# A change to a kernel

A Trainium2 kernel in raw Bass. Each change is traced through the code before it is run; then its result is given, and at the end why.

## The inputs

From the reference program:

~~~python
kernel_name = 'mk_macaron_d1_jaxref_r4_aebc8a'
_drawn_inputs = setup_inputs
def setup_inputs(seed: int=0):
    np.random.seed(seed)
    _w = jnp.asarray
    def _L0_attn_setup():
        import jax, jax.numpy as jnp
        import numpy as np
        NUM_HEADS = 16
        LN_EPS = 1e-05
        FEAT_EPS = 0.0001
        key = jax.random.key(seed)
        ks = jax.random.split(key, 4)
        B, L, D = (2, 512, 256)
        scale = 0.02
        return {'x': jax.random.normal(ks[0], (B, L, D), dtype=jnp.float32), 'Wqkv': jax.random.normal(ks[1], (3 * D, D), dtype=jnp.float32) * scale, 'bqkv': jnp.zeros((3 * D,), dtype=jnp.float32), 'Wout': jax.random.normal(ks[2], (D, D), dtype=jnp.float32) * scale, 'bout': jnp.zeros((D,), dtype=jnp.float32), 'gamma': jnp.ones((D,), dtype=jnp.float32), 'beta': jnp.zeros((D,), dtype=jnp.float32)}
    _L0_attn_in = _L0_attn_setup()
    def _L0_ffn_setup():
        import jax, jax.numpy as jnp
        import numpy as np
        BLOCK = 16
        _GRID = jnp.array([0.0, 0.5, 1.0, 1.5, 2.0, 3.0, 4.0, 6.0], dtype=jnp.float32)
        _MID = jnp.array([0.25, 0.75, 1.25, 1.75, 2.5, 3.5, 5.0], dtype=jnp.float32)
        def fp4_quant_dequant(x):
            shape = x.shape
            xb = x.reshape(shape[:-1] + (shape[-1] // BLOCK, BLOCK))
            scale = jnp.max(jnp.abs(xb), axis=-1, keepdims=True) / 6.0
            scale = jnp.maximum(scale, jnp.float32(1e-12))
            xn = xb / scale
            idx = jnp.searchsorted(_MID, jnp.abs(xn))
            q = _GRID[idx] * jnp.sign(xn) * scale
            return q.reshape(shape)
        def fp4_linear(x, w):
            xq = fp4_quant_dequant(x)
            wq = fp4_quant_dequant(w)
            return jnp.einsum('bsk,nk->bsn', xq, wq)
        key = jax.random.key(seed)
        k1, k2, k3, k4 = jax.random.split(key, 4)
        H, I = (256, 704)
        x = jax.random.normal(k1, (4, 1024, H), dtype=jnp.float32)
        w_gate = jax.random.normal(k2, (I, H), dtype=jnp.float32) * 0.02
        w_up = jax.random.normal(k3, (I, H), dtype=jnp.float32) * 0.02
        w_down = jax.random.normal(k4, (H, I), dtype=jnp.float32) * 0.02
        return {'x': x, 'w_gate': w_gate, 'w_up': w_up, 'w_down': w_down}
    _L0_ffn_in = _L0_ffn_setup()
    _d = {'L0_attn_x': _L0_attn_in['x'], 'L0_attn_Wqkv': _L0_attn_in['Wqkv'], 'L0_attn_bqkv': _L0_attn_in['bqkv'], 'L0_attn_Wout': _L0_attn_in['Wout'], 'L0_attn_bout': _L0_attn_in['bout'], 'L0_attn_gamma': _L0_attn_in['gamma'], 'L0_attn_beta': _L0_attn_in['beta'], 'L0_ffn_w_gate': _L0_ffn_in['w_gate'], 'L0_ffn_w_up': _L0_ffn_in['w_up'], 'L0_ffn_w_down': _L0_ffn_in['w_down']}
    _x0 = _d['L0_attn_x']
    _d['L0_attn_x'] = jax.random.normal(jax.random.fold_in(jax.random.key(seed), 1), (16, 1024, 256), dtype=_x0.dtype)
    del _x0
    return _d
def setup_inputs(seed=0):
    import zlib
    import numpy as np
    out = dict(_drawn_inputs(seed))
    spreads = {'L0_attn_bqkv': (0.0, 0.1),
     'L0_attn_bout': (0.0, 0.1),
     'L0_attn_gamma': (1.0, 0.2),
     'L0_attn_beta': (0.0, 0.1)}
    factors = {'L0_ffn_w_gate': 3.281, 'L0_ffn_w_up': 3.259, 'L0_ffn_w_down': 3.286}
    for name, (base, spread) in spreads.items():
        noise = np.random.default_rng([zlib.crc32(name.encode()), seed]).standard_normal(out[name].shape)
        drawn = base * np.exp(spread * noise) if base else spread * noise
        out[name] = jnp.asarray(drawn.astype(out[name].dtype))
    for name, factor in factors.items():
        out[name] = (out[name] * factor).astype(out[name].dtype)
    return out
~~~

## The kernel

This version passes the check below. Parts that the changes do not touch are left out, as marked.

~~~python
from contextlib import ExitStack
from dataclasses import dataclass
from typing import Callable
import math
import concourse.bass as bass
from concourse import mybir
F32 = mybir.dt.float32
F16 = mybir.dt.float16
BF16 = mybir.dt.bfloat16
I16 = mybir.dt.int16
I32 = mybir.dt.int32
ALU = mybir.AluOpType
ACT = mybir.ActivationFunctionType
AXX = mybir.AxisListType.X
RMAX = bass.bass_isa.ReduceOp.max
P = 128
D = 256
DC = D // P
INNER = 704
SUB = P // 2
BLK = 16
XB = D // BLK
HB = INNER // BLK
HEADS, E = 16, 16
LN_EPS = 1e-5
FEAT_EPS = 1e-4
MIN_SCALE = 1e-12
EXP_MASK = 0x7F800000
HALF_MIN = 2.0 ** -14
TO_CODE = 1.5 * 2.0 ** 32
RPOW2_BITS = float((2 * 127 + 14) << 23)
WS = 2.0 ** 13
HL = 2 * INNER
HLC = HL // P
HIC = -(-INNER // P)
GU_SLICES = [(0, 512), (512, 1024), (1024, 2 * INNER)]
def blocks(ap):
    return ap.rearrange("p (b k) -> p b k", k=BLK)
def over_block(ap, n):
    return ap.unsqueeze(2).to_broadcast([ap.shape[0], n, BLK])
def column(ap, t):
    return ap[:, bass.ds(t, 1)]
def valid(t, n):
    return not isinstance(t, int) or 0 <= t < n
TURN = 8
ATTN_TURN = 4
def in_order(eng, step, first, end):
    for i in range(first, end):
        step(eng, i, i % 2)
def in_turns(eng, step, first, end, turn):
    with eng.Fori(first, end - turn + 1, turn) as i:
        for k in range(turn):
            step(eng, i + k, (first + k) % 2)
FIRST, DEPTH = 12, 6
def stages(eng, N, ffn_0, attn, ffn_1, ffn_ahead=6):
    first, ahead = FIRST, 4
    def loop_end(n_ahead, begin, turn):
        return begin + (N - n_ahead - begin) // turn * turn
    in_turns(eng, ffn_0, first, loop_end(ffn_ahead, first, TURN), TURN)
# ... lines 60 to 72 left out
def macaron(nc, x, wqkv, bqkv, wout, bout, gamma, beta, wg, wu, wd, out):
    B, L, _ = x.shape
    N = B * L // P
    CH = L // P
    x_t = x.rearrange("b (c p) d -> (b c) p d", p=P)
    out_t = out.rearrange("b (c p) d -> (b c) p d", p=P)
    with ExitStack() as whole:
        def sem(name):
            return whole.enter_context(nc.semaphore(name))
        def sbuf(name, shape, dt=F32, scope=whole):
            return scope.enter_context(nc.sbuf_tensor(name, shape, dt))
# ... lines 84 to 95 left out
        A = attention_constants(sbuf, N)
        area = (nc.sbuf_base + 31) // 32 * 32
        sbuf("stage_area", [P, (nc.sbuf_usable_end - nc.sbuf_base) // 4 - 16])
        def at(name, offset, shape, dt=F32):
            return nc.alloc_sbuf_tensor_at(name, shape, dt, offset=area + offset)
# ... lines 101 to 265 left out
def prepare_ffn(nc, sem, scratch, wg, wu, wd, wgu_hi, wgu_lo, wd_hi, wd_lo, unscale, ident, ident16, minus_half, eps, minus_one, offsets):
    COLS = DC * INNER
    NB = COLS // BLK
    RT = INNER // SUB
    GATE_UP, DOWN = (0, 1), 2
    PREPARED = 9
    with ExitStack() as scope:
        names = ("gate", "up", "down")
        taken = 0
        def sb(shape, dt=F32):
            nonlocal taken
            cols = math.prod(shape[1:]) * (1 if dt == F32 else 0.5)
            first, taken = taken, taken + -(-int(cols) // 8) * 8
            part = scratch[0:shape[0], first:first + int(cols)]
            return part if dt == F32 else part.bitcast(dt)
# ... lines 281 to 292 left out
        first_tile = scope.enter_context(nc.psum_tensor("ps_first_tile", [P, 3, 512]))
        ps = scope.enter_context(nc.psum_tensor("ps_prep", [P, 5, 1024], F16))
# ... lines 295 to 303 left out
        def load_gate_up(sp):
            for w, src in zip(GATE_UP, (wg, wu)):
                for kc in range(DC):
                    sp.dma_start(raw[w][kc * SUB:(kc + 1) * SUB].rearrange("p (t k) -> p t k", t=RT),
                                 src[:, kc * P:(kc + 1) * P].rearrange("(t p) k -> p t k", p=SUB)).then_inc(loaded[w], 16)
        def load_down(sp):
            sp.dma_start(raw[DOWN].rearrange("p (t k) -> p t k", t=DC), wd.rearrange("(t p) k -> p t k", p=P)).then_inc(loaded[DOWN], 16)
# ... lines 311 to 328 left out
        def mark(ins):
            nonlocal n_step
            n_step += 1
            ins.then_inc(step, 1)
        def then(dve, ins):
            mark(ins)
            dve.wait_ge(step, n_step)
        def scales(dve, w):
            if w == 0:
                dve.wait_ge(zeroed, PREPARED)
                dve.wait_ge(ident_done, 4)
            dve.wait_ge(loaded[w], 16 if w == DOWN else 16 * DC)
            then(dve, nc.vector.tensor_reduce(inv[w], blocks(raw[w]), AXX, ALU.max, apply_absolute_value=True))
            nc.vector.tensor_reduce(top[w // DOWN][:, w:w + 1], inv[w], AXX, ALU.max).then_inc(top_ready, 1)
            then(dve, nc.vector.tensor_scalar(scale[w], inv[w], 1.0 / (6.0 * HALF_MIN), MIN_SCALE / HALF_MIN, ALU.mult, ALU.max))
            nc.vector.reciprocal(inv[w], scale[w]).then_inc(inv_ready, 1)
        def quotients(pool, w):
            pool.wait_ge(inv_ready, w + 1)
            nc.gpsimd.tensor_tensor(blocks(raw[w]), blocks(raw[w]), over_block(inv[w], NB), ALU.mult).then_inc(y_ready, 1)
        def tops(dve, n):
            dve.wait_ge(top_turned, n + 1)
            most = gtop[:, n:n + 1]
            then(dve, nc.vector.tensor_reduce(most, ps_tops[n][0], AXX, ALU.max))
            then(dve, nc.vector.tensor_scalar(most, most, 1e-30, None, ALU.max))
            then(dve, nc.vector.tensor_scalar(most.bitcast(I32), most.bitcast(I32), EXP_MASK, None, ALU.bitwise_and))
            nc.vector.tensor_scalar(diag[n], ident[:, 0:4], most, None, ALU.mult).then_inc(diag_ready, 1)
        def powers(dve, first, end):
            at = slice(first, end)
            dve.wait_ge(pow_ready, first // DOWN + 1)
            then(dve, nc.vector.tensor_copy(pow2[:, at], ps_tops[first // DOWN][1][:, at]))
            then(dve, nc.vector.reciprocal(up2[:, at], pow2[:, at]))
            mark(nc.vector.tensor_scalar(up2[:, at], up2[:, at], WS, None, ALU.mult))
            if first == DOWN:
                then(dve, nc.vector.tensor_scalar(unscale[:, at], pow2[:, at], 1.0 / WS, 0.5 * HALF_MIN, ALU.mult, ALU.mult))
            else:
                then(dve, nc.vector.tensor_scalar(unscale[:, at], pow2[:, at], 1.0 / WS, None, ALU.mult))
        def values(dve, w):
            dve.wait_ge(odd_ready, w + 1)
            mark(nc.vector.tensor_scalar(q[w].bitcast(I16), odd[w].bitcast(I16), TO_CODE, TO_CODE, ALU.add, ALU.subtract))
            then(dve, nc.vector.tensor_scalar(scale[w], scale[w], up2[:, w:w + 1], None, ALU.mult))
            nc.vector.tensor_tensor(blocks(raw[w]), blocks(q[w]), over_block(scale[w], NB), ALU.mult).then_inc(val_ready, 1)
        def by_chunk(w):
            return raw[w].rearrange("p (c h) -> p c h", c=DC) if w == DOWN else raw[w]
        def upper(act, w):
            act.wait_ge(val_ready, w + 1)
            if w == DOWN:
                nc.scalar.activation(hi_down[:, :, 0:INNER], by_chunk(w), ACT.Copy)
                nc.scalar.activation(hi_down[:, :, INNER:], by_chunk(w)[:, :, 0:SUB], ACT.Copy).then_inc(hi_ready, 1)
            else:
                nc.scalar.activation(hi[w], raw[w], ACT.Copy).then_inc(hi_ready, 1)
        def lower(dve, w):
            dve.wait_ge(val_ready, w + 1)
            dve.wait_ge(hi_ready, w + 1)
            if w == DOWN:
                nc.vector.tensor_tensor(lo_down[:, :, 0:INNER], by_chunk(w), hi_down[:, :, 0:INNER], ALU.subtract).then_inc(lo_ready[w], 1)
            else:
                nc.vector.tensor_tensor(lo[w], raw[w], hi[w], ALU.subtract).then_inc(lo_ready[w], 1)
# ... lines 386 to 392 left out
        def turn_tops(pe, n):
            if n == 0:
                pe.wait_ge(ident_done, 4)
            pe.wait_ge(top_ready, DOWN + n)
            nc.tensor.transpose(ps_tops[n][0], top[n], ident[:]).then_inc(top_turned, 1)
        def all_powers(pe, n):
            pe.wait_ge(diag_ready, n + 1)
            nc.tensor.matmul(ps_tops[n][1], ones, diag[n], start=True, stop=True).then_inc(pow_ready, 1)
        def tensor_gate_up(pe):
            for s, (w, n, src, _) in enumerate(sets):
# ... lines 403 to 410 left out
                for j, a in enumerate(src):
                    last = nc.tensor.transpose(ps[:, s % 3, j * P:(j + 1) * P], a, ident16[:])
                last.then_inc(set_turned, 1)
            drained(pe)
        def turn_hi(sp):
            sp.wait_ge(hi_ready, DOWN + 1)
            for t in range(DC):
                at = slice(t * P, (t + 1) * P)
                sp.dma_start_transpose(wd_hi[:, 0:HIC, at], hi_down[:, t, :]).then_inc(turned, 16)
                sp.dma_start_transpose(wd_hi[:, HIC:HLC, at], hi_down[:, t, SUB:INNER]).then_inc(turned, 16)
        def turn_lo(sp):
            sp.wait_ge(lo_ready[DOWN], 1)
            for t in range(DC):
                sp.dma_start_transpose(wd_lo[:, :, t * P:(t + 1) * P], lo_down[:, t, :]).then_inc(turned, 16)
        def down_turned(eng):
            eng.wait_ge(turned, 3 * DC * 16)
        def rounds(act, w):
            if w == 0:
                act.wait_ge(zeroed, PREPARED)
            act.wait_ge(y_ready, w + 1)
            nc.scalar.activation(quarter[w], raw[w], ACT.Identity, bias=offsets[:, 0:1], scale=4.0 / HALF_MIN).then_inc(quarter_ready, 1)
            act.wait_ge(quarter_ready, w + 1)
            nc.scalar.activation(odd[w], quarter[w], ACT.Identity, bias=offsets[:, 1:2], scale=HALF_MIN / 4.0).then_inc(odd_ready, 1)
        def from_bank(s):
            return ps[:, s % 3, 0:len(sets[s][2]) * P].rearrange("p (t c j) -> p c t j", c=DC, j=SUB)
        def copies_hi(act):
            for s in range(4):
                act.wait_ge(set_turned, s + 1)
                nc.scalar.activation(sets[s][3], from_bank(s), ACT.Copy).then_inc(hi_copied, 1)
        def copies_lo(dve):
            for s in range(4, 8):
                dve.wait_ge(set_turned, s + 1)
                nc.vector.tensor_copy(sets[s][3], from_bank(s)).then_inc(lo_copied, 1)
        def drained(eng):
            eng.wait_ge(hi_copied, 4)
            eng.wait_ge(lo_copied, 4)
# ... lines 447 to 449 left out
FFN_SEMS = ("added", "neg_mean", "var", "var_eps", "rstd", "shift", "xn", "x_scale_hi", "x_scale_lo", "x_split", "turn", "xT_even", "xT_odd",
            "gate_done", "up_done", "silu", "h", "h_scale_hi", "h_unscale", "h_scale_lo", "h_split", "hT_even", "hT_odd",
            "down_done", "h_top", "h_pow2", "h_rpow2", "amax", "scale", "inv", "y", "quarter", "odd", "q")
X_AHEAD = 4
W = INNER + D
def ffn_places(**first):
    places, at = {}, 45696
    for name, size in (("h_unscale", 512), ("neg_mean", 4), ("var", 4), ("rstd", 4), ("shift", 4), ("scale", 4 * (W // BLK)), ("h_scale_hi", 2 * HB), ("h_scale_lo", 4 * HB), ("h_top", 4), ("h_pow2", 4), ("h_rpow2", 4)):
        size = -(-size // 32) * 32
        if name in ("h_unscale", "h_top"):
            places[name], at = at, at + size
        else:
            places[name], at = (at, at + size), at + 2 * size
    return places | first
FFN_PLACES = (ffn_places(hT=(0, 2816), h_hl=(5632, 8448), q=(11264, 13184), hx=(15104, 18944), y=22784, quarter=26624, odd=28544, silu=30464, xT=(33280, 34304),
# ... lines 465 to 467 left out
def ffn(nc, S, T, at, N, half, x_sb, x_t, out_t, wgu_hi, wgu_lo, wd_hi, wd_lo, unscale, minus_half, eps, minus_one, offsets,
        x_loaded, attn_added, stored):
    base, round_base = half * N, half * (N + X_AHEAD)
    with ExitStack() as scope:
        place = FFN_PLACES[half]
        def sb(name, shape, dt=F32):
            return at(f"ffn{half}_{name}", place[name], shape, dt)
        def pair(name, shape, dt=F32):
            return [at(f"ffn{half}_{name}{j}", place[name][j], shape, dt) for j in range(2)]
        def psum(name, shape, dt=F32):
            return scope.enter_context(nc.psum_tensor(f"ffn{half}_{name}", shape, dt))
# ... lines 479 to 506 left out
        def ready(eng, name, t, k=1, per=1):
            eng.wait_ge(S[name], (t + base) * per + k)
        def freed(eng, name, t, bufs, per=1):
            before = t + base - bufs + 1
            if not (isinstance(before, int) and before <= 0):
                eng.wait_ge(S[name], before * per)
        def turned(eng, name, t, par):
            eng.wait_ge(S[name + ("_even", "_odd")[par]], (t + base - par) * 8 + 16)
        def turned_before(eng, name, t, par):
            if not (isinstance(t + base, int) and t + base < 2):
                turned(eng, name, t - 2, par)
        def round_ready(eng, name, r):
            eng.wait_ge(S[name], r + X_AHEAD + round_base + 1)
        def round_freed(eng, name, r, bufs):
            before = r + X_AHEAD + round_base - bufs + 1
            if not (isinstance(before, int) and before <= 0):
                eng.wait_ge(S[name], before)
        def in_round(r):
            if not valid(r, N) and not valid(r + X_AHEAD, N):
                return None
            return slice(0 if valid(r, N) else INNER, W if valid(r + X_AHEAD, N) else INNER)
        def blocks_in(cols):
            return slice(cols.start // BLK, cols.stop // BLK)
        def load(sp, t):
            if not (isinstance(t, int) and t == 0):
                sp.wait_ge(x_loaded, t * 16)
                sp.sem_inc(S["turn"], 1)
            sp.dma_start(x_sb[:, t, :], x_t[t]).then_inc(x_loaded, 16)
        def sync_step(sp, i, par):
# ... lines 536 to 539 left out
            if valid(tx, N):
                ready(sp, "x_split", tx)
                sp.sem_inc(S["turn"], 1)
                freed(sp, "up_done", tx, 2)
                sp.sem_inc(S["turn"], 1)
                sp.dma_start_transpose(xT[par][:], x_hl[par][:]).then_inc(S["xT" + even_odd], 16)
            if valid(th, N):
                ready(sp, "h_split", th)
                sp.sem_inc(S["turn"], 1)
                freed(sp, "down_done", th, 2)
                sp.sem_inc(S["turn"], 1)
                sp.dma_start_transpose(hT[par][:], h_hl[par][:]).then_inc(S["hT" + even_odd], 16)
            if half == 1 and valid(to, N):
                ready(sp, "added", to)
                sp.sem_inc(S["turn"], 1)
# ... lines 555 to 637 left out
        def scalar_step(act, i, par):
# ... lines 639 to 649 left out
            if valid(tm, N):
                if half == 1 and isinstance(tm, int) and tm == 0:
                    for even_odd in ("_even", "_odd"):
                        act.wait_ge(T["xT" + even_odd], N * 8)
                if half == 0:
                    act.wait_ge(x_loaded, (tm + 1) * 16)
                else:
                    act.wait_ge(attn_added, tm + 1)
                freed(act, "shift", tm, 2)
                nc.scalar.activation(scaled_x[:], x_sb[:, tm, :], ACT.Copy, scale=-1.0 / (16.0 * D), accum_out=neg_mean[par][:]).then_inc(S["neg_mean"], 1)
            if valid(tm, N):
                ready(act, "neg_mean", tm)
                freed(act, "var_eps", tm, 2)
            if valid(ts, N):
                ready(act, "h_rpow2", ts)
                freed(act, "h_split", ts, 2)
                nc.scalar.activation(h_scale_hi[oth][:], scale[oth][:, 0:HB], ACT.Copy, scale=h_rpow2[oth][:]).then_inc(S["h_scale_hi"], 1)
                nc.scalar.activation(column(h_unscale, ts), h_pow2[oth][:], ACT.Copy, scale=unscale[:, 2:3]).then_inc(S["h_unscale"], 1)
            if valid(tm, N):
                nc.scalar.activation(squares[par][:], x_sb[:, tm, :], ACT.Square, bias=neg_mean[par][:], scale=1.0 / 16.0, accum_out=var[par][:]).then_inc(S["var"], 1)
            if valid(tn, N):
                if half == 1 and isinstance(tn, int) and tn < 2:
                    act.wait_ge(T["v_done"], N)
                    act.wait_ge(T["k_odd"], N + tn - 1)
                ready(act, "shift", tn)
                round_freed(act, "y", i + 1, 2)
            if back:
                round_ready(act, "quarter", i - 1)
                round_freed(act, "q", i - 1, 1)
                if half == 1 and isinstance(i, int) and i == 1 - X_AHEAD:
                    act.wait_ge(T["num_done"], N)
                nc.scalar.activation(odd[:, back], quarter[:, back], ACT.Identity, bias=offsets[:, 1:2], scale=HALF_MIN / 4.0).then_inc(S["odd"], 1)
            if valid(tn, N):
                nc.scalar.activation(hx[oth][:, INNER:], x_sb[:, tn, :], ACT.Identity, bias=shift[oth][:], scale=rstd[oth][:]).then_inc(S["xn"], 1)
        def tensor_step(pe, i, par):
            tg, td = i, i - 4
            if valid(tg, N):
                if half == 1 and isinstance(tg, int) and tg == 0:
                    pe.wait_ge(T["kv_first"], N)
                    pe.wait_ge(T["o_ready"], N)
                turned(pe, "xT", tg, par)
                freed(pe, "silu", tg, 2)
                freed(pe, "h", tg, 2)
                terms = [(c, wgu_hi, c % DC) for c in range(2 * DC)] + [(c, wgu_lo, c) for c in range(DC)]
                for s, (a, b) in enumerate(GU_SLICES):
                    for n, (c, w, k) in enumerate(terms):
                        last = nc.tensor.matmul(ps_gu[par][:, a:b], xT[par][:, c, :], w[:, k, a:b], start=(n == 0), stop=(n == len(terms) - 1))
                    if s == 1:
                        last.then_inc(S["gate_done"], 1)
                last.then_inc(S["up_done"], 1)
            if valid(td, N):
                if half == 1 and isinstance(td, int) and td == 0:
                    pe.wait_ge(T["z_gamma"], N)
                turned(pe, "hT", td, par)
                freed(pe, "added", td, 1)
                terms = [(c, wd_hi) for c in range(HLC)] + [(c, wd_lo) for c in range(HIC)]
                for n, (c, w) in enumerate(terms):
                    last = nc.tensor.matmul(ps_down[:, 0:D], hT[par][:, c, :], w[:, c, :], start=(n == 0), stop=(n == len(terms) - 1))
                last.then_inc(S["down_done"], 1)
        return Programs(sync_step, vector_step, gpsimd_step, scalar_step, tensor_step)
ATTN_SEMS = ("sums", "stats", "var", "rstd", "shift", "xn", "x_hi", "x_split", "turn", "xT_even", "xT_odd", "qk_done", "relu", "exp", "feat", "k_even", "k_odd",
             "q_feat", "q_rows", "v_done", "v_nat", "v_eo_even", "v_eo_odd", "kT_done", "k_nat", "scores_done", "masked", "kv_done", "kv_first", "kv_second",
             "mid", "before", "num_done", "den", "rden", "o_ready", "o_hi", "o_split", "oT_even", "oT_odd", "proj_done",
             "z_sums", "z_stats", "z_gamma", "x_beta", "consts", "w_turned")
PAIRS = P // (2 * E)
VW = E + 1
QT = 3 * DC
@dataclass
class Constants:
    w_hi: object
    w_lo: object
    unscale: object
    o_scale: object
    one: object
    rows: object
    causal: object
    diag: object
    even: object
    odd: object
    of_pair: object
# ... lines 730 to 736 left out
def attention_constants(sbuf, N):
    def sb(name, shape, dt=F32):
        return sbuf("attn_" + name, shape, dt)
    return Constants(sb("w_hi", [P, QT + DC, DC, P], F16), sb("w_lo", [P, QT + DC, DC, P], F16), sb("unscale", [P, 2]), sb("o_scale", [P, 3]), sb("one", [P, 1]),
                     sb("rows", [P, 3, D]), sb("causal", [P, SUB]), sb("diag", [P, DC, 2 * PAIRS]), sb("even", [P, 1]), sb("odd", [P, 1]),
                     sb("of_pair", [P, 2]), sb("of_pair_eps", [P, 2]), sb("eps2", [P, 2]), sb("own", [P, DC, PAIRS]), sb("ones3", [P, P], BF16), sb("bout3", [P, D], BF16),
                     sb("feat_eps", [P, 1]), sb("keep", [P, N]))
ATTN_PLACES = {"o": 8352, "oT": (1024, 2048), "o_hl": (9376, 4096), "mid": (5632, 6176), "before": (6720, 7264), "first": 7808, "second": 11264, "k_nat": 12352, "zg": 13376,
# ... lines 745 to 748 left out
def attention(nc, S, at, N, x_sb, A, ident, minus_half, eps, F, attn_added, set_up):
    unscale, o_scale, one, rows, causal, diag, even, odd, of_pair, of_pair_eps, eps2, own, ones3, bout3, feat_eps, keep = (
        A.unscale, A.o_scale, A.one, A.rows, A.causal, A.diag, A.even, A.odd, A.of_pair, A.of_pair_eps, A.eps2, A.own, A.ones3, A.bout3, A.feat_eps, A.keep)
    with ExitStack() as scope:
        def sb(name, shape, dt=F32):
            return at("attn_" + name, ATTN_PLACES[name], shape, dt)
        def pair(name, shape, dt=F32):
            return [at(f"attn_{name}{j}", ATTN_PLACES[name][j], shape, dt) for j in range(2)]
        def psum(name, shape, dt=F32):
            return scope.enter_context(nc.psum_tensor("attn_" + name, shape, dt))
# ... lines 759 to 766 left out
        q_feat = pair("q_feat", [P, DC, P])
        q_rows = pair("q_rows", [P, DC, 2, P])
        k_eo = pair("k_eo", [P, DC, 2, 2, SUB])
        k_nat = sb("k_nat", [P, D])
        v_nat = pair("v_nat", [P, 2, HEADS // 2, VW])
        v_eo = pair("v_eo", [P, 2, 2, HEADS // 2, VW])
# ... lines 773 to 775 left out
        before = pair("before", [P, DC, PAIRS, VW])
# ... lines 777 to 788 left out
        def ready(eng, name, t, k=1, per=1):
            eng.wait_ge(S[name], t * per + k)
        def freed(eng, name, t, bufs, per=1):
            before = t - bufs + 1
            if not (isinstance(before, int) and before <= 0):
                eng.wait_ge(S[name], before * per)
        def last_turned(eng, name):
            eng.wait_ge(F[name], N * 8)
        def half(s):
            return slice(s * SUB, (s + 1) * SUB)
        def quarter(u):
            return slice(u * SUB // 2, (u + 1) * SUB // 2)
        ps_kT, ps_v = ps_kT_first[:, 0:D], ps_v_second[:, 0:D]
        WIDE = DC * PAIRS * VW
        num = ps_num[:, :, 0:WIDE].rearrange("p g (h w) -> p g h w", w=VW)
        def half_state(s):
            return (ps_kT_first, ps_v_second)[s][:, D:D + WIDE]
        def by_head(ap):
            return ap.rearrange("p c k w -> p (c k) w")
        def own_head():
            return own[:].rearrange("p c k -> p (c k)").unsqueeze(2).to_broadcast([P, DC * PAIRS, VW])
        def placed(eng, t, par):
            eng.wait_ge(S[("v_eo_even", "v_eo_odd")[par]], (t - par) * 32 + 64)
        def turned(eng, name, t, par):
            eng.wait_ge(S[name + ("_even", "_odd")[par]], (t - par) * 8 + 16)
        def turned_before(eng, name, t, par):
            if not (isinstance(t, int) and t < 2):
                turned(eng, name, t - 2, par)
        def sync_step(sp, i, par):
            tx, tv, to, oth = i + 3, i + 1, i - 1, 1 - par
            even_odd = ("_even", "_odd")[oth]
            if valid(tv, N):
                ready(sp, "v_nat", tv)
                sp.sem_inc(S["turn"], 1)
                freed(sp, "num_done", tv, 2)
                sp.sem_inc(S["turn"], 1)
                for s in range(2):
                    for a in range(2):
                        sp.dma_start(v_eo[oth][half(a), s, a], v_nat[oth][half(s), a]).then_inc(S["v_eo" + even_odd], 16)
            if valid(to, N):
                ready(sp, "o_split", to)
                sp.sem_inc(S["turn"], 1)
                freed(sp, "proj_done", to, 2)
                sp.sem_inc(S["turn"], 1)
                sp.dma_start_transpose(oT[oth][:], o_hl[oth][:]).then_inc(S["oT" + even_odd], 16)
            if valid(tx, N):
                ready(sp, "x_split", tx)
                sp.sem_inc(S["turn"], 1)
                freed(sp, "v_done", tx, 2)
                sp.sem_inc(S["turn"], 1)
                sp.dma_start_transpose(xT[oth][:], x_hl[oth][:]).then_inc(S["xT" + even_odd], 16)
        def vector_step(dve, i, par):
            oth = 1 - par
            ts, tf, tm, tz, ta = i + 4, i + 1, i - 1, i - 3, i - 4
            if valid(ts, N):
                if isinstance(ts, int) and ts == 0:
                    dve.wait_ge(S["consts"], CONSTS)
# ... lines 846 to 855 left out
            if valid(tm, N):
                ready(dve, "scores_done", tm)
                nc.vector.tensor_tensor(scores[:].rearrange("p g c s j q -> p (g c s j) q"), ps_sc[:].rearrange("p g c s j q -> p (g c s j) q"),
                                        causal[:].unsqueeze(1).to_broadcast([P, 4 * PAIRS, SUB]), ALU.mult).then_inc(S["masked"], 1)
            if valid(tz, N):
                ready(dve, "z_sums", tz)
# ... lines 862 to 876 left out
                nc.vector.scalar_tensor_tensor(by_head(before[par][:]), by_head(mid[oth][:]), column(keep, i), by_head(second[:]), ALU.mult, ALU.add).then_inc(S["before"], 1)
# ... lines 878 to 896 left out
            if valid(i, N) and not (isinstance(i, int) and i == N - 1):
                ready(dve, "kv_done", i)
                freed(dve, "before", i, 1)
                nc.vector.scalar_tensor_tensor(by_head(second[:]), half_state(1).rearrange("p (h w) -> p h w", w=VW), column(keep, i + 1), own_head(), ALU.mult, ALU.mult).then_inc(S["kv_second"], 1)
            if valid(i, N):
                ready(dve, "kv_done", i)
                freed(dve, "mid", i, 1)
                if isinstance(i, int) and i == 0:
                    last_turned(dve, "hT_even")
                nc.vector.tensor_tensor(by_head(first[:]), half_state(0).rearrange("p (h w) -> p h w", w=VW), own_head(), ALU.mult).then_inc(S["kv_first"], 1)
        def gpsimd_step(pool, i, par):
            oth = 1 - par
            tn, tx, tm, to, tb, tz = i + 3, i + 2, i - 1, i - 2, i - 3, i - 3
            if isinstance(i, int) and i == -1:
                pool.wait_ge(F["q"], N + X_AHEAD)
                for j in range(2):
                    nc.gpsimd.memset(v_nat[j][:], 1.0).then_inc(set_up, 1)
                    nc.gpsimd.memset(v_eo[j][:], 0.0).then_inc(set_up, 1)
            if isinstance(i, int) and i == 1:
                last_turned(pool, "hT_even")
# ... lines 917 to 921 left out
                    nc.gpsimd.memset(x_hl[j][:, D - 1:D], 1.0)
                    nc.gpsimd.memset(x_hl[j][:, 2 * D - 1:], 0.0)
            if valid(i, N):
                ready(pool, "feat", i)
                freed(pool, "scores_done", i, 2)
                pool.sem_inc(S["turn"], 1)
                k = expo[par][:, DC:2 * DC, :].rearrange("p c (s t) -> p c s t", s=2)
                nc.gpsimd.tensor_scalar(k_eo[par][:, :, :, 0, :], k, FEAT_EPS, even[:], ALU.add, ALU.mult).then_inc(S["k_even"], 1)
                nc.gpsimd.tensor_scalar(k_eo[par][:, :, :, 1, :], k, FEAT_EPS, odd[:], ALU.add, ALU.mult).then_inc(S["k_odd"], 1)
            if valid(to, N):
                ready(pool, "o_hi", to)
                nc.gpsimd.tensor_tensor(o_hl[par][:, D:], o[:], o_hl[par][:, 0:D], ALU.subtract).then_inc(S["o_split"], 1)
            if valid(tm, N):
                ready(pool, "kv_first", tm)
                if not (isinstance(tm, int) and tm == 0):
                    pool.wait_ge(S["before"], tm)
                freed(pool, "num_done", tm, 2)
                nc.gpsimd.tensor_tensor(by_head(mid[oth][:]), by_head(before[oth][:]), by_head(first[:]), ALU.add).then_inc(S["mid"], 1)
            if valid(tx, N):
                ready(pool, "x_hi", tx)
                nc.gpsimd.tensor_tensor(x_hl[par][:, D:2 * D - 1], xn[:, 0:D - 1], x_hl[par][:, 0:D - 1], ALU.subtract).then_inc(S["x_split"], 1)
            both = slice(0 if valid(tn, N) else 1, 2 if valid(tz, N) else 1)
            if valid(tn, N):
                ready(pool, "stats", tn)
                freed(pool, "xn", tn, 2)
            if valid(tz, N):
                ready(pool, "z_stats", tz)
                if not (isinstance(tz, int) and tz < 2):
                    pool.wait_ge(attn_added, tz - 1)
            if valid(tn, N) or valid(tz, N):
                nc.gpsimd.tensor_tensor(rstd[oth][:, both], mv[oth][:].rearrange("p (s two) -> p s two", two=2)[:, both, 1], eps2[:, both], ALU.add).then_inc(S["var"], 1)
                pool.wait_ge(S["var"], i + 4)
                nc.gpsimd.tensor_tensor(rstd[oth][:, both], rstd[oth][:, both], minus_half[:, both], ALU.pow).then_inc(S["rstd"], 1)
            if valid(tn, N):
                pool.wait_ge(S["rstd"], i + 4)
                pool.sem_inc(S["turn"], 1)
                nc.gpsimd.tensor_scalar(shift[oth][:], mv[oth][:, 0:1], -1.0, rstd[oth][:, 0:1], ALU.mult, ALU.mult).then_inc(S["shift"], 1)
            if valid(tb, N):
                nc.gpsimd.tensor_tensor(x_sb[:, tb, :], x_sb[:, tb, :], rows[:, 2, :], ALU.add).then_inc(S["x_beta"], 1)
        def scalar_step(act, i, par):
            oth = 1 - par
            tn, tf, to = i + 3, i + 1, i - 2
            if valid(to, N):
                ready(act, "o_ready", to)
                turned_before(act, "oT", to, par)
                nc.scalar.activation(o_hl[par][:, 0:D], o[:], ACT.Copy).then_inc(S["o_hi"], 1)
            if valid(i, N):
                ready(act, "feat", i)
                freed(act, "num_done", i, 2)
                nc.scalar.activation(q_feat[par][:], expo[par][:, 0:DC, :], ACT.Identity, bias=feat_eps[:]).then_inc(S["q_feat"], 1)
                for j in range(2):
                    last = nc.scalar.activation(q_rows[par][:, :, j, :], expo[par][:, 0:DC, :], ACT.Identity, bias=of_pair_eps[:, j:j + 1], scale=of_pair[:, j:j + 1])
                last.then_inc(S["q_rows"], 1)
            if valid(tf, N):
                if isinstance(tf, int) and tf == 0:
                    act.wait_ge(S["consts"], CONSTS)
                    act.wait_ge(F["q"], N + X_AHEAD)
                ready(act, "qk_done", tf)
                freed(act, "q_feat", tf, 2)
                freed(act, "q_rows", tf, 2)
                freed(act, "k_odd", tf, 2)
                freed(act, "kT_done", tf, 2)
                nc.scalar.activation(expo[oth][:], ps_qk[:], ACT.Relu, bias=one[:], scale=unscale[:, 1:2]).then_inc(S["relu"], 1)
                if isinstance(tf, int) and tf == 0:
                    act.wait_ge(set_up, 4)
                ready(act, "v_done", tf)
                freed(act, "kv_done", tf, 2)
                if not (isinstance(tf, int) and tf < 2):
                    placed(act, tf - 2, oth)
                nc.scalar.activation(v_nat[oth][:].rearrange("p a j w -> p (a j) w")[:, :, 0:E], blocks(ps_v), ACT.Copy, scale=unscale[:, 0:1]).then_inc(S["v_nat"], 1)
                ready(act, "relu", tf)
                nc.scalar.activation(expo[oth][:], expo[oth][:], ACT.Exp, scale=-1.0).then_inc(S["exp"], 1)
            if valid(i, N):
                ready(act, "kT_done", i)
                freed(act, "kv_done", i, 1)
                if isinstance(i, int) and i == 0:
                    act.wait_ge(F["h_split"], N)
                nc.scalar.activation(k_nat[:], ps_kT, ACT.Identity, bias=feat_eps[:]).then_inc(S["k_nat"], 1)
            if valid(tn, N):
                ready(act, "shift", tn)
                freed(act, "x_split", tn, 1)
                nc.scalar.activation(xn[:], x_sb[:, tn, :], ACT.Identity, bias=shift[oth][:], scale=rstd[oth][:, 0:1]).then_inc(S["xn"], 1)
            if valid(tn, N):
                ready(act, "xn", tn)
                turned_before(act, "xT", tn, oth)
                nc.scalar.activation(x_hl[oth][:, 0:D - 1], xn[:, 0:D - 1], ACT.Copy).then_inc(S["x_hi"], 1)
        def three_terms(aT):
            return [(aT[:, c], w, c % DC) for c, w in [(c, A.w_hi) for c in range(2 * DC)] + [(c, A.w_lo) for c in range(DC)]]
        def tensor_step(pe, i, par):
            oth = 1 - par
            tf, tn, to = i + 1, i - 1, i - 2
            if valid(tf, N):
                if isinstance(tf, int) and tf == 0:
                    pe.wait_ge(S["consts"], CONSTS)
                    pe.wait_ge(S["w_turned"], 64)
                    pe.wait_ge(F["h"], N)
                turned(pe, "xT", tf, oth)
                freed(pe, "feat", tf, 1)
                terms = three_terms(xT[oth])
                for col in range(2 * DC):
                    for n, (aT, w, k) in enumerate(terms):
                        last = nc.tensor.matmul(ps_qk[:, col, :], w[:, col, k], aT, start=(n == 0), stop=(n == len(terms) - 1))
                last.then_inc(S["qk_done"], 1)
            if valid(i, N):
                ready(pe, "feat", i)
                freed(pe, "kv_first", i, 1)
                for c in range(DC):
                    last = nc.tensor.transpose(ps_kT[:, c * P:(c + 1) * P], expo[par][:, DC + c, :], ident[:])
                last.then_inc(S["kT_done"], 1)
            if valid(tf, N):
                if valid(i, N):
                    ready(pe, "v_nat", i)
                    if not (isinstance(i, int) and i == 0):
                        pe.wait_ge(S["kv_second"], i)
                for n, (aT, w, k) in enumerate(terms):
                    last = nc.tensor.matmul(ps_v.rearrange("p (t m) -> p t m", t=DC), aT, w[:, 2 * DC:QT, k], start=(n == 0), stop=(n == len(terms) - 1))
                last.then_inc(S["v_done"], 1)
            if valid(tn, N):
                if isinstance(tn, int) and tn == 0:
                    pe.wait_ge(F["y"], N + X_AHEAD)
                ready(pe, "mid", tn)
                if not (isinstance(tn, int) and tn == 0):
                    pe.wait_ge(S["before"], tn)
                ready(pe, "q_feat", tn)
                placed(pe, tn, oth)
                ready(pe, "masked", tn)
                freed(pe, "o_ready", tn, 1)
            if valid(i, N):
                ready(pe, "k_odd", i)
                ready(pe, "q_rows", i)
                freed(pe, "masked", i, 1)
            if valid(tn, N):
                for c in range(DC):
                    for r in range(PAIRS):
                        for u in range(4):
                            s, m = u // 2, u % 2
                            h = c * PAIRS + r % 2 * 2
                            nc.tensor.matmul(num[quarter(u), r // 2, h:h + 2, :], scores[:, r // 2, c, s, r % 2, quarter(m)], v_eo[oth][:, s, :, c * PAIRS + r, :],
                                             start=(c == 0 and r % 2 == 0), stop=False, skip_group_check=True)
                for c in range(DC):
                    for s, st in enumerate((before, mid)):
                        for g in range(2):
                            last = nc.tensor.matmul(num[half(s), g, c * PAIRS:(c + 1) * PAIRS, :], q_feat[oth][half(g), c, half(s)], st[oth][half(g), c],
                                                    start=False, stop=True, skip_group_check=True)
                last.then_inc(S["num_done"], 1)
            if valid(i, N):
                for c in range(DC):
                    for s in range(2):
                        for a in range(2):
                            for g in range(2):
                                last = nc.tensor.matmul(ps_sc[half(a), g, c, s], k_eo[par][half(g), c, s, a], q_rows[par][half(g), c, :, half(s)], start=True, stop=True)
                last.then_inc(S["scores_done"], 1)
            if valid(i, N):
                ready(pe, "k_nat", i)
                pe.sem_inc(S["turn"], 1)
                ready(pe, "v_nat", i + 1 if valid(tf, N) else i)
                if not valid(tf, N):
                    pe.wait_ge(S["kv_second"], N - 1)
                pe.sem_inc(S["turn"], 1)
                for c in range(DC):
                    for g in range(2):
                        for s in range(2):
                            j = c * PAIRS + g * 2
                            own_v = v_nat[par][half(s), :, j:j + 2, :].rearrange("p a j w -> p j a w")
                            last = nc.tensor.matmul(half_state(s)[half(g), c * PAIRS * VW:(c + 1) * PAIRS * VW].rearrange("p (j a w) -> p j a w", a=2, w=VW),
                                                    k_nat[half(s), c * P + g * SUB:c * P + (g + 1) * SUB], own_v, start=True, stop=True)
                last.then_inc(S["kv_done"], 1)
            if valid(to, N):
                if isinstance(to, int) and to == 0:
# ... lines 1091 to 1095 left out
                for n, (aT, w, k) in enumerate(terms):
                    last = nc.tensor.matmul(ps_z[:, 0:D].rearrange("p (t m) -> p t m", t=DC), aT, w[:, QT:, k], start=False, stop=(n == len(terms) - 1))
                last.then_inc(S["proj_done"], 1)
        return Programs(sync_step, vector_step, gpsimd_step, scalar_step, tensor_step)
CONSTS = 14
def prepare_attention(nc, sem, S, scratch, CH, wqkv, bqkv, wout, bout, gamma, beta, ident, top, all_powers_at, A):
    unscale, o_scale, rows, diag, of_pair, eps2, bout3, keep = A.unscale, A.o_scale, A.rows, A.diag, A.of_pair, A.eps2, A.bout3, A.keep
    taken = 0
    def sb(shape, dt=F32):
        nonlocal taken
        cols = math.prod(shape[1:]) * (1 if dt == F32 else 0.5)
        first, taken = taken, taken + -(-int(cols) // 8) * 8
        part = scratch[0:shape[0], first:first + int(cols)]
        return part if dt == F32 else part.bitcast(dt)
# ... lines 1110 to 1124 left out
    LOADS = 5 + 2 * DC + 2 * (HEADS // 2)
    parts = (slice(0, QT * D), slice(QT * D, (QT + DC) * D))
    def load(sp):
        sp.dma_start(raw[:, 0:2 * DC, :], wqkv[0:2 * D].rearrange("(t p) k -> p t k", p=P)).then_inc(loaded, 16)
        for n in range(DC):
            for g in range(2):
                sp.dma_start(raw[:, QT + n, g * P:(g + 1) * P].rearrange("p (c m) -> p c m", c=DC),
                             wout[n * P:(n + 1) * P].rearrange("p (c g m) -> p g c m", c=DC, g=2)[:, g]).then_inc(loaded, 16)
        sp.dma_start(bias_in[:, 0:2 * DC], bqkv[0:2 * D].rearrange("(t p) -> p t", p=P), allow_slow_non_contiguous=True).then_inc(loaded, 16)
    def load_v(sp, first, end):
        for j in range(first, end):
            pair_of = slice(2 * D + j * 2 * E, 2 * D + (j + 1) * 2 * E)
            sp.dma_start(raw[j * E:(j + 1) * E, 2 * DC:QT, :], wqkv[pair_of].rearrange("(a e) k -> e a k", a=2)).then_inc(loaded, 16)
            sp.dma_start(bias_in[j * E:(j + 1) * E, 2 * DC:QT], bqkv[pair_of].rearrange("(a e) -> e a", a=2), allow_slow_non_contiguous=True).then_inc(loaded, 16)
    def load_rows(sp):
        for j, v in enumerate((bout, gamma, beta)):
            sp.dma_start(rows[:, j, :], v.unsqueeze(0).to_broadcast([P, D])).then_inc(loaded, 16)
    def turn(sp, k):
        sp.wait_ge(split, 2)
        part, dst = ((hi, A.w_hi), (lo, A.w_lo))[k % 2]
        n = (QT + DC) // 2
        at = slice(k // 2 * n, (k // 2 + 1) * n)
        sp.dma_start_transpose(dst[:, at].rearrange("p t c m -> p (t c) m"), part[:, at.start * D:at.stop * D]).then_inc(S["w_turned"], 16)
    def turned(sp):
        sp.wait_ge(S["w_turned"], 64)
# ... lines 1150 to 1167 left out
    def masks(act):
        act.wait_ge(causal_ready, 1)
        for a in range(2):
            at = slice(a * SUB, (a + 1) * SUB)
            nc.scalar.activation(A.causal[at], causal_all[at, at], ACT.Copy).then_inc(done, 1)
    def centre(pool):
        pool.wait_ge(loaded, 16 * LOADS)
        nc.gpsimd.tensor_tensor(raw[:, 0:QT, 0:D - 1], raw[:, 0:QT, 0:D - 1], raw[:, 0:QT, D - 1:D].to_broadcast([P, QT, D - 1]), ALU.subtract).then_inc(centred, 1)
        pool.wait_ge(centred, 1)
        nc.gpsimd.tensor_scalar(raw[:, 0:2 * DC, D - 1], bias_in[:, 0:2 * DC], 1.0, None, ALU.add).then_inc(with_bias, 1)
        nc.gpsimd.tensor_scalar(raw[:, 2 * DC:QT, D - 1], bias_in[:, 2 * DC:QT], 0.0, None, ALU.add).then_inc(with_bias, 1)
    n_step = 0
    def mark(ins):
        nonlocal n_step
        n_step += 1
        ins.then_inc(step, 1)
    def then(dve, ins):
        mark(ins)
        dve.wait_ge(step, n_step)
    def tops(dve):
# ... lines 1188 to 1192 left out
        for w, at in enumerate(parts):
            last = nc.vector.tensor_reduce(top[:, w:w + 1], raw_all[:, at], AXX, ALU.max, apply_absolute_value=True)
        last.then_inc(top_ready, 1)
        dve.wait_ge(even_ready, 1)
        nc.vector.tensor_scalar(A.odd[:], A.even[:], -1.0, 1.0, ALU.mult, ALU.add).then_inc(done, 1)
# ... lines 1198 to 1200 left out
    def tops_made(pe):
        pe.wait_ge(top_ready, 1)
    def take_powers(dve):
        mark(nc.vector.tensor_copy(pow2, all_powers_at[:, 0:2]))
# ... lines 1205 to 1218 left out
    def upper(act):
        act.wait_ge(scaled, 1)
        for w, at in enumerate(parts):
            nc.scalar.activation(raw_all[:, at], raw_all[:, at], ACT.Copy, scale=up2[:, w:w + 1]).then_inc(in_units, 1)
            act.wait_ge(in_units, w + 1)
            nc.scalar.activation(hi[:, at], raw_all[:, at], ACT.Copy).then_inc(hi_ready, 1)
    def lower(pool):
        for w, at in enumerate(parts):
            pool.wait_ge(hi_ready, w + 1)
            nc.gpsimd.tensor_tensor(lo[:, at], raw_all[:, at], hi[:, at], ALU.subtract).then_inc(split, 1)
# ... lines 1229 to 1251 left out
_INS = ["L0_attn_x", "L0_attn_Wqkv", "L0_attn_bqkv", "L0_attn_Wout", "L0_attn_bout", "L0_attn_gamma", "L0_attn_beta",
        "L0_ffn_w_gate", "L0_ffn_w_up", "L0_ffn_w_down"]
def kernel(**inputs):
# ... lines 1255 to 1260 left out
    for name in _INS:
        a = _np.ascontiguousarray(inputs[name])
        arrays[f"in_{name}"] = a
        args.append(nc.dram_tensor(f"in_{name}", a.shape, _mybir.dt.from_np(a.dtype), kind="ExternalInput").ap())
    shape = arrays["in_L0_attn_x"].shape
    args.append(nc.dram_tensor("out", shape, _mybir.dt.float32, kind="ExternalOutput").ap())
# ... lines 1267 to 1270 left out
~~~

## The check

Each version is built for the chip and then run in the instruction-level simulator with its race detector on. The run must end, and the outputs must be finite and agree with the reference within bounds. A version can fail by a data race, a semaphore race, a deadlock, NaN or inf, wrong values, a read of memory that it has not written, or a refusal by the build. The simulator fills memory that was never written with NaN and refuses most reads of bytes that still belong to an earlier tile. The race detector takes semaphore waits and drains, with what follows from them, as order. Queue order serves between TensorE's matmuls and transposes, except in the row-tile case below; on another engine it does not order a compute instruction's write after an earlier compute instruction's read, whatever the distance. It also counts as data races, when nothing orders them, two engines on one PSUM bank and 32-partition quadrant, reads included; two matmuls from different row tiles of one tiling mode into one bank and quadrant; and two Pool instructions in which different Q7 cores both read or both write the same 16 partitions, the cores being counted from each operand's start partition. A wait on an engine's compute instruction covers its earlier compute instructions. Most reads of SBUF or PSUM bytes last written under another tensor's name are refused, padding included.

## Change 1, to the kernel above

~~~diff
--- before.py
+++ after.py
@@ -708,7 +708,7 @@
                 last.then_inc(S["down_done"], 1)
         return Programs(sync_step, vector_step, gpsimd_step, scalar_step, tensor_step)
 ATTN_SEMS = ("sums", "stats", "var", "rstd", "shift", "xn", "x_hi", "x_split", "turn", "xT_even", "xT_odd", "qk_done", "relu", "exp", "feat", "k_even", "k_odd",
-             "q_feat", "q_rows", "v_done", "v_nat", "v_eo_even", "v_eo_odd", "kT_done", "k_nat", "scores_done", "masked", "kv_done", "kv_first", "kv_second",
+             "q_feat", "q_rows", "v_done", "v_nat", "v_own", "v_eo_even", "v_eo_odd", "kT_done", "k_nat", "scores_done", "masked", "kv_done", "kv_first", "kv_second",
              "mid", "before", "num_done", "den", "rden", "o_ready", "o_hi", "o_split", "oT_even", "oT_odd", "proj_done",
              "z_sums", "z_stats", "z_gamma", "x_beta", "consts", "w_turned")
 PAIRS = P // (2 * E)
@@ -808,7 +808,7 @@
         def own_head():
             return own[:].rearrange("p c k -> p (c k)").unsqueeze(2).to_broadcast([P, DC * PAIRS, VW])
         def placed(eng, t, par):
-            eng.wait_ge(S[("v_eo_even", "v_eo_odd")[par]], (t - par) * 32 + 64)
+            eng.wait_ge(S[("v_eo_even", "v_eo_odd")[par]], (t - par) * 16 + 32)
         def turned(eng, name, t, par):
             eng.wait_ge(S[name + ("_even", "_odd")[par]], (t - par) * 8 + 16)
         def turned_before(eng, name, t, par):
@@ -822,9 +822,8 @@
                 sp.sem_inc(S["turn"], 1)
                 freed(sp, "num_done", tv, 2)
                 sp.sem_inc(S["turn"], 1)
-                for s in range(2):
-                    for a in range(2):
-                        sp.dma_start(v_eo[oth][half(a), s, a], v_nat[oth][half(s), a]).then_inc(S["v_eo" + even_odd], 16)
+                for a in range(2):
+                    sp.dma_start(v_eo[oth][half(a), 1 - a, a], v_nat[oth][half(1 - a), a]).then_inc(S["v_eo" + even_odd], 16)
             if valid(to, N):
                 ready(sp, "o_split", to)
                 sp.sem_inc(S["turn"], 1)
@@ -997,6 +996,12 @@
                 if isinstance(i, int) and i == 0:
                     act.wait_ge(F["h_split"], N)
                 nc.scalar.activation(k_nat[:], ps_kT, ACT.Identity, bias=feat_eps[:]).then_inc(S["k_nat"], 1)
+            if valid(tf, N):
+                ready(act, "v_nat", tf)
+                freed(act, "num_done", tf, 2)
+                for a in range(2):
+                    last = nc.scalar.activation(v_eo[oth][half(a), a, a], v_nat[oth][half(a), a], ACT.Copy)
+                last.then_inc(S["v_own"], 1)
             if valid(tn, N):
                 ready(act, "shift", tn)
                 freed(act, "x_split", tn, 1)
@@ -1044,6 +1049,7 @@
                     pe.wait_ge(S["before"], tn)
                 ready(pe, "q_feat", tn)
                 placed(pe, tn, oth)
+                ready(pe, "v_own", tn)
                 ready(pe, "masked", tn)
                 freed(pe, "o_ready", tn, 1)
             if valid(i, N):
~~~

### Trace

1. The diff, hunk by hunk.
   - ATTN_SEMS gains "v_own".
   - `placed` changes from `(t - par) * 32 + 64` to `(t - par) * 16 + 32`, on v_eo_even and v_eo_odd.
   - `sync_step`: four DMAs v_nat to v_eo become two, with s = 1 - a.
   - `scalar_step`: after k_nat, two ACT copies `v_eo[oth][half(a), a, a]` from `v_nat[oth][half(a), a]`, with waits on v_nat and num_done and one increment of v_own.
   - `tensor_step`: PE waits on v_own before the num matmuls.

2. Is the coverage of v_eo complete? The old loop wrote (half(a), s, a) from (half(s), a) for four (s, a).
   - New DMA, a=0: partitions 0-63, slot [1,0], from partitions 64-127 of v_nat[.,0]. For a=1: partitions 64-127, slot [0,1], from partitions 0-63 of v_nat[.,1]. These are the old (1,0) and (0,1).
   - New ACT, a=0: partitions 0-63, slot [0,0]. For a=1: partitions 64-127, slot [1,1]. These are the old (0,0) and (1,1), and source and destination partitions agree, so no cross-partition move is asked of ScalarE.
   - Each is [64, 8, 17] of the default F32, column 16 holding the memset one. The remaining slots keep the Pool memset's zeros. ACT and DMA bytes are disjoint.

3. Does the DMA count match? Each tile raises its parity's semaphore by 2 × 16 = 32.
   - t=0, par 0: 0 + 32 = 32. t=1, par 1: 32. t=2: 64. t=64: 64 × 16 + 32 = 1056 = 33 × 32, and tile 64 is the 33rd even tile. t=127: 126 × 16 + 32 = 2048 = 64 × 32.
   - Could two tiles' DMAs share the semaphore in flight? SP issues tile tv only after num_done ≥ tv - 1, which is tile tv-2's num matmuls, and those waited `placed` for tv-2. The full count had therefore arrived. The Trainium skill on DMA warns about shared in-flight semaphores; across tiles that does not arise, and a tile's own two DMAs are only waited for at their full sum.
   - Other printed callers: ACT's `placed(act, tf - 2, oth)` and PE's `placed(pe, tn, oth)` both use the new formula.

4. Does ACT read finished v_nat? `ready(act, "v_nat", tf)` waits for v_nat ≥ tf + 1, raised by the v_nat activation earlier in the same step. The ones column comes from the Pool memset, and `act.wait_ge(set_up, 4)` at tf = 0 covers all four memsets, v_eo's included. So the ACT write of v_eo also follows the memset of the same bytes, under the same tensor names.

5. Is ACT's overwrite of v_eo ordered against PE's reads of two tiles before? `freed(act, "num_done", tf, 2)` gives before = tf - 1. At tf=2 it waits for num_done ≥ 1 (tile 0); at tf=64, ≥ 63 (tiles 0 to 62); at tf=127, ≥ 126 (tiles to 125). Tiles 0 and 1 use fresh buffers. The reader of v_eo[oth] was tile tf-2, which is covered. The write after ACT's own earlier write follows too, because PE waited v_own for that tile.

6. ACT's new read of v_nat adds a write-after-read on ACT itself: v_nat[oth] is rewritten two steps later, and queue order does not count there. Does any wait cover it?
   - At step i the v_nat write is preceded by `freed(act, "q_feat", tf, 2)`, that is q_feat ≥ tf - 1 = i, so tile i-1's q_feat, issued in step i-1, has finished.
   - The old read was issued in step i-2, and a wait on an engine's compute instruction covers its earlier compute instructions. For tf=2 (i=1): q_feat ≥ 1 is tile 0 at step 0, and the read of tile 0's v_nat was at step -1. For tf=127 the distance is the same.
   The write is thus ordered behind the read by q_feat.

7. Does PE see both ACT copies? v_own rises only on the second copy, whose completion covers the first. PE waits `ready(pe, "v_own", tn)`, v_own ≥ tn + 1: 1 for tile 0, 65 for tile 64, 128 for tile 127. One increment per tile with valid tf gives 128 in all. ACT is the only printed incrementer, so no semaphore race arises.

8. Can the new ACT wait deadlock? In ACT step i it needs num_done ≥ i, tile i-1's num, which PE runs in its step i. ACT holds back xn and x_hi of tile i+3 and everything later.
   - PE before that point needs v_own i-1 (ACT step i-2), v_nat i (ACT step i-1), q_feat i-1, q_rows i (ACT step i, earlier), k_odd i (Pool, from feat i), xT of i+1 (x_hi issued at ACT step i-2), mid i-1, masked i-1, and o_ready for tile i-2.
   - Pool reaches mid i-1 after o_split of tile i-2, whose o_hi is first in ACT step i. Pool's x_split follows mid.
   - SP's v DMAs of tile i-1 lead its step i-2; the preceding SP step needs x_split of tile i, long done.
   - DVE step i may want exp i+1, which ACT issued before the new lines.
   Nothing printed needs x_hi of tile i+3. Moreover, ACT step i+1 opens with o_ready for i-1, so nearly the same wait already existed a little later. Parts of `vector_step` and `gpsimd_step` are left out.

9. Phase boundaries. At tf=0 ACT has waited F["q"] ≥ N + X_AHEAD, so ffn_0's rounds are finished before the first new copy, and PE's F["y"] wait for tile 0 needs no later ACT work. At i=1 (tf=2) num_done ≥ 1 is therefore reachable on the printed waits. The lines of `stages` that interleave the phases are left out.

10. Reuse by ffn_1. Tile 127's v_own is issued in ACT step 126, before k_nat of tile 127, so kv_done ≥ 128 covers it, and num_done ≥ 128 does directly. The places table and several ffn_1 waits are left out; a hidden wait on v_eo's old total would be stranded, but every printed use goes through `placed`.

11. Legality: ACT Copy from SBUF to SBUF starting at partition 0 or 64, no PSUM touched, so no bank question. By the Trainium skill on ScalarE, copy is in every table set. One more semaphore is small against the skill's 256.

12. Weighing: no printed line yields a race, a wrong value or a cycle. The riskiest new access is ACT's unannounced read of v_nat against its own rewrite, closed by `freed(act, "q_feat", tf, 2)`; next is the ACT write of v_eo, closed by `freed(act, "num_done", tf, 2)`. The residue is hidden waits. The forecast is that the version passes.

Verdict before the run: it passes the check (chance of passing: 88 in 100).

### Result

The version passed the check. It also gave the right result on a Trainium2 chip.

## Why change 1 passed

A near version failed with a data race:

~~~text
RaceCondition: Serialization hazard (Pool instruction with Q7 core 4 reading SBUF partitions 64-79 then Pool instruction with Q7 core 0 reading SBUF partitions 64-79): the earlier instruction is Pool instruction #955 and engine Pool is only synchronized with Pool instructions through #950 when the current instruction issues; two Q7 cores both reading, or both writing, the same 16 SBUF partitions at the same time can corrupt data and hang the Pool engine (seen on trn2 hardware). Make the Pool engine wait for the earlier instruction's completion before it issues the current one.
Earlier instruction:
[cut]
~~~

From that version to this one:

~~~diff
--- before.py
+++ after.py
@@ -937,11 +937,4 @@
                 freed(pool, "num_done", tm, 2)
                 nc.gpsimd.tensor_tensor(by_head(mid[oth][:]), by_head(before[oth][:]), by_head(first[:]), ALU.add).then_inc(S["mid"], 1)
-            if valid(i, N):
-                ready(pool, "v_nat", i)
-                freed(pool, "num_done", i, 2)
-                pool.sem_inc(S["turn"], 1)
-                for a in range(2):
-                    last = nc.gpsimd.tensor_copy(v_eo[par][half(a), a, a], v_nat[par][half(a), a])
-                last.then_inc(S["v_own"], 1)
             if valid(tx, N):
                 ready(pool, "x_hi", tx)
@@ -993,5 +986,4 @@
                 ready(act, "v_done", tf)
                 freed(act, "kv_done", tf, 2)
-                freed(act, "v_own", tf, 2)
                 if not (isinstance(tf, int) and tf < 2):
                     placed(act, tf - 2, oth)
@@ -1005,4 +997,10 @@
                     act.wait_ge(F["h_split"], N)
                 nc.scalar.activation(k_nat[:], ps_kT, ACT.Identity, bias=feat_eps[:]).then_inc(S["k_nat"], 1)
+            if valid(tf, N):
+                ready(act, "v_nat", tf)
+                freed(act, "num_done", tf, 2)
+                for a in range(2):
+                    last = nc.scalar.activation(v_eo[oth][half(a), a, a], v_nat[oth][half(a), a], ACT.Copy)
+                last.then_inc(S["v_own"], 1)
             if valid(tn, N):
                 ready(act, "shift", tn)
~~~

The place most easily broken is the engine that makes the same-partition copies `v_eo[oth][half(a), a, a]`. Here ScalarE makes them, and it has no Q7 cores.

In the near version Pool ran `nc.gpsimd.tensor_copy(v_eo[par][half(a), a, a], v_nat[par][half(a), a])`. At a=1 the operands start at partition 64, so core 0 serves partitions 64-79. In a Pool instruction starting at partition 0, core 4 serves them. The message states the rule: two cores both reading the same 16 partitions need a completion wait between them. It reports #955 with core 4, then core 0, with Pool synchronised only through #950. The later one is the a=1 copy: of the Pool instructions that the repair removes, it alone reads partitions 64-79, and it does so from core 0. The earlier is likely a nearby full-width Pool instruction such as the second `k_eo` tensor_scalar, which no printed wait on Pool separates from the copy and which precedes it already at i=0, before any `mid` add has run. The listing is cut, so the earlier one is not named.

On ScalarE two other orders remain, both held by code. `freed(act, "num_done", tf, 2)` keeps the write behind PE's reads of two tiles before. The near version's `freed(act, "v_own", tf, 2)` could go because `freed(act, "q_feat", tf, 2)` requires q_feat ≥ i before tile i+1's v_nat write. That covers tile i-1's copy, issued in step i-2.

The trace in hindsight. Steps 5 and 6 decided it: num_done ≥ tf - 1 covers tile tf-2's reader, and q_feat ≥ i covers the copy issued two steps before. The counts in step 3 recompute: 32 per tile, 1056 at tile 64, 2048 at tile 127. 

Steps 8, 9 and 10 rested partly on left-out lines of `vector_step`, `gpsimd_step`, `stages` and the places table. The passing run settles their doubts for this version: no deadlock, no stranded wait on v_eo's old total. The trace had no cause to weigh Q7 cores, since the change adds no Pool instruction.

To carry over. When part of a DMA move is given to a compute engine on half the partitions, check which engine takes it: on Pool, an operand starting at partition 64 shifts the Q7 core map against full-width neighbours, and where two cores then both read, or both write, the same 16 partitions and nothing already orders the two instructions, it needs a completion wait or an explicit drain. On ScalarE, check that some wait covers its own earlier read before the source is rewritten.
